# Opening of the first value phase: a smaller first load, Q11 of x split into three pieces, and the matching W11 layout, semaphores and opening matmuls

A Trainium2 kernel in raw Bass, reviewed for correctness before it was run.

## The reference

~~~python
import numpy as np
import jax
import jax.numpy as jnp
def _softmax(x, axis=-1):
    return jax.nn.softmax(x, axis=axis)
def _gelu(x):
    return jax.nn.gelu(x, approximate=True)
def _silu(x):
    return jax.nn.silu(x)
def _sigmoid(x):
    return jax.nn.sigmoid(x)
def _layernorm(x, axis=-1, eps=1e-05):
    m = jnp.mean(x, axis=axis, keepdims=True)
    v = jnp.var(x, axis=axis, keepdims=True)
    return (x - m) / jnp.sqrt(v + eps)
def _scatter_add(tgt, idx, src, axis=0):
    return tgt.at[idx].add(src)
def _segment_sum(src, seg, n):
    return jax.ops.segment_sum(src, seg, n)
kernel_name = 'mk_cond_resid_d1_seqx_r2_7f8ea8'
def setup_inputs(seed: int=0):
    np.random.seed(seed)
    _w = jnp.asarray
    def _rec_inputs():
        import jax
        import jax.numpy as jnp
        _rk = jax.random.key(seed)
        x = -5.722e-05 + 0.9998 * jax.random.normal(jax.random.fold_in(_rk, 1), (2, 2048, 512), jnp.float32)
        _lenS = 2048 - jax.random.randint(jax.random.fold_in(_rk, 7), (2,), 0, max(1, 2048 // 4) + 1, jnp.int32)
        _lenS2 = 2048 - jax.random.randint(jax.random.fold_in(_rk, 8), (2,), 0, max(1, 2048 // 4) + 1, jnp.int32)
        cond_1024 = -0.0142567 + 1.00875 * jax.random.normal(jax.random.fold_in(_rk, 11), (2, 512), jnp.float32)
        return (x, cond_1024)
    x, cond_1024 = _rec_inputs()
    def _L0_cond_setup():
        import jax, jax.numpy as jnp
        import numpy as np
        MODEL_DIM = 512
        NUM_HEADS = 16
        HEAD_DIM = MODEL_DIM // NUM_HEADS
        BATCH = 16
        KEY_LEN = 2048
        key = jax.random.key(seed)
        ks = jax.random.split(key, 10)
        u = lambda k, shape: jax.random.uniform(k, shape, jnp.float32, -0.5, 0.5)
        return {'hidden_states': jax.random.normal(ks[0], (BATCH, 1, MODEL_DIM), jnp.float32), 'key_value_states': jax.random.normal(ks[1], (BATCH, KEY_LEN, MODEL_DIM), jnp.float32), 'Wq': u(ks[2], (MODEL_DIM, MODEL_DIM)), 'bq': u(ks[3], (MODEL_DIM,)), 'Wk': u(ks[4], (MODEL_DIM, MODEL_DIM)), 'bk': u(ks[5], (MODEL_DIM,)), 'Wv': u(ks[6], (MODEL_DIM, MODEL_DIM)), 'bv': u(ks[7], (MODEL_DIM,)), 'Wo': u(ks[8], (MODEL_DIM, MODEL_DIM)), 'bo': u(ks[9], (MODEL_DIM,))}
    _L0_cond_all = _L0_cond_setup()
    _L0_cond_in = {k: v for k, v in _L0_cond_all.items() if k in ('Wq', 'bq', 'Wk', 'bk', 'Wv', 'bv', 'Wo', 'bo')}
    del _L0_cond_all
    return {'x': x, 'cond_1024': cond_1024, 'L0_cond_Wq': _L0_cond_in['Wq'], 'L0_cond_bq': _L0_cond_in['bq'], 'L0_cond_Wk': _L0_cond_in['Wk'], 'L0_cond_bk': _L0_cond_in['bk'], 'L0_cond_Wv': _L0_cond_in['Wv'], 'L0_cond_bv': _L0_cond_in['bv'], 'L0_cond_Wo': _L0_cond_in['Wo'], 'L0_cond_bo': _L0_cond_in['bo']}
def reference(x, cond_1024, L0_cond_Wq, L0_cond_bq, L0_cond_Wk, L0_cond_bk, L0_cond_Wv, L0_cond_bv, L0_cond_Wo, L0_cond_bo):
    import jax
    import jax.numpy as jnp
    def _L0_cond_ref(hidden_states, key_value_states, Wq, bq, Wk, bk, Wv, bv, Wo, bo):
        import jax, jax.numpy as jnp
        import numpy as np
        MODEL_DIM = 512
        NUM_HEADS = 16
        HEAD_DIM = MODEL_DIM // NUM_HEADS
        BATCH = 16
        KEY_LEN = 2048
        B, K = (key_value_states.shape[0], key_value_states.shape[1])
        H, Dh = (NUM_HEADS, HEAD_DIM)
        q = hidden_states @ Wq.T + bq
        k = key_value_states @ Wk.T + bk
        v = key_value_states @ Wv.T + bv
        q = q.reshape(B, 1, H, Dh).transpose(0, 2, 1, 3)
        k = k.reshape(B, K, H, Dh).transpose(0, 2, 1, 3)
        v = v.reshape(B, K, H, Dh).transpose(0, 2, 1, 3)
        q = q / jnp.sqrt(jnp.asarray(Dh, q.dtype))
        scores = jnp.einsum('bhqd,bhkd->bhqk', q, k)[:, :, 0, :]
        attn = jnp.clip(scores, 0.0, 1.0)
        context = attn[..., None] * v
        context = context.transpose(0, 2, 1, 3).reshape(B, K, H * Dh)
        output = context @ Wo.T + bo
        return output
    x = x + _L0_cond_ref(cond_1024[:, None, :], x, L0_cond_Wq, L0_cond_bq, L0_cond_Wk, L0_cond_bk, L0_cond_Wv, L0_cond_bv, L0_cond_Wo, L0_cond_bo)
    return x
_drawn_inputs = setup_inputs
def setup_inputs(seed=0):
    import zlib
    import numpy as np
    out = dict(_drawn_inputs(seed))
    spreads = {}
    factors = {'L0_cond_bo': 5.945}
    for name, (base, spread) in spreads.items():
        noise = np.random.default_rng([zlib.crc32(name.encode()), seed]).standard_normal(out[name].shape)
        drawn = base * np.exp(spread * noise) if base else spread * noise
        out[name] = jnp.asarray(drawn.astype(out[name].dtype))
    for name, factor in factors.items():
        out[name] = (out[name] * factor).astype(out[name].dtype)
    return out
~~~

## The kernel before

This version passed the check below.

Parts that the change does not touch are left out, as marked.

~~~python
from contextlib import ExitStack
import numpy as np
import concourse.bass as bass
from concourse import mybir
P = 128
BATCH = 2
LEN = 2048
D = 512
HEADS = 16
HEAD_DIM = D // HEADS
KT = D // P
MT = D // P
NT = D // P
ROWS = 512
SUPERS = 4
HALF = 2 * ROWS
WBLOCK = 2 * 256
WARM_UP = 9
SCALE = float(HEAD_DIM) ** -0.5
SIDE = P // 2
COPIES = SIDE // HEADS
C_SAME = 0
C_HEAD = C_SAME + P
C_ONE = C_HEAD + HEADS
C_COND = C_ONE + 2 * BATCH * HEADS
C_COLS = C_COND + KT * BATCH
C_ALL = C_COLS + 4 * MT
F32 = mybir.dt.float32
F32R = mybir.dt.float32r
ALU = mybir.AluOpType
ACT = mybir.ActivationFunctionType
B11, B21, T2, T1, T3, T4, B22 = range(7)
W11, W12, S2, S1, S3, W22, S4 = range(7)
W21 = S3
Q11, Q12, Q21, Q22 = range(4)
FIRST_PHASE_KINDS = (B11, B21, T3, B22)
VALUES, OUTPUTS = "values", "outputs"
PHASES = ((VALUES, 0), (VALUES, 1), (OUTPUTS, 0), (VALUES, 2), (OUTPUTS, 1), (VALUES, 3), (OUTPUTS, 2), (OUTPUTS, 3))
LAST = len(PHASES) - 1
VALUES_AT = [PHASES.index((VALUES, s)) for s in range(SUPERS)]
OUTPUTS_AT = [PHASES.index((OUTPUTS, s)) for s in range(SUPERS)]
LAST_PIECES = ((0, 0, ROWS), (1, 0, ROWS // 2), (1, ROWS // 2, ROWS // 2))
def made(kind, phase):
    return phase + (kind in FIRST_PHASE_KINDS)
def build(nc, first_t, w21_t, x_t, wv_t, wo_t, wq_t, wk_t, constants, out_t):
    with ExitStack() as ctx:
        def sb(name, shape, dtype=F32):
            return ctx.enter_context(nc.sbuf_tensor(name, shape, dtype))
        def sem(name):
            return ctx.enter_context(nc.semaphore(name))
        x_raw = sb("x_raw", [P, 4, HALF])
        x_sum = sb("x_sum", [P, HALF])
        work = [sb(f"work{n}", [P, 4, HALF]) for n in range(3)]
        form_hi = sb("form_hi", [P, 7, 2, ROWS], F32R)
        form_lo = sb("form_lo", [P, 7, 2, ROWS], F32R)
        wv_hi = sb("wv_hi", [P, 7, 2, 256], F32R)
        wv_lo = sb("wv_lo", [P, 7, 2, 256], F32R)
        wo_hi = sb("wo_hi", [P, 7, 2, 256], F32R)
# ... lines 59 to 65 left out
        q_sum = sb("q_sum", [P, MT, BATCH])
        q_heads = sb("q_heads", [P, MT, BATCH * HEADS])
        a_full = sb("a_full", [P, 6, BATCH * HEADS])
        bk_q = sb("bk_q", [P, MT, BATCH])
        c_score = sb("c_score", [P, BATCH])
        cond = const[:, C_COND:C_COND + KT * BATCH].rearrange("p (k b) -> p k b", k=KT)
        bq, bk, bv, bo = (const[:, C_COLS + n * MT:C_COLS + (n + 1) * MT] for n in range(4))
        warm = nc.const_aps.tensor(1.0, [P, ROWS], dtype=mybir.dt.bfloat16)
        cond_home, q_home = (of[:, S4, :, :].rearrange("p t n -> p (t n)") for of in (wo_hi, wo_lo))
        cond_parts = cond_home.rearrange("p (k n) -> p k n", k=KT)
        q_parts = q_home.rearrange("p (m n) -> p m n", m=MT)
        q_rows, a_rows = relu[:, 0, :], relu[:, 1, :]
        first_x = [work[1][:, k, 0:ROWS] for k in range(2)]
        w11_raw = work[1][:, 0:2, ROWS:ROWS + 256]
        w21_raw = x_sum[:, 0:WBLOCK].rearrange("p (k n) -> p k n", k=2)
        second_w = {form: x_raw[:, Q11, n * WBLOCK:(n + 1) * WBLOCK].rearrange("p (k n) -> p k n", k=2)
                    for n, form in enumerate((W12, W22))}
        wv_raw = {W11: w11_raw, W21: w21_raw, **second_w}
        wv_sums = work[1][:, 2:4, :]
        wo_raw, wo_sums = work[2][:, 0:2, :], work[2][:, 2:4, :]
        def wblock(raw, n):
            return raw.rearrange("p t (b n) -> p (t b) n", n=WBLOCK)[:, n, :]
        def wq_raw(k):
            return work[0][:, (Q12, Q22)[k // 2], k % 2 * ROWS:(k % 2 + 1) * ROWS]
        def wk_raw(m):
            return wblock(wo_sums, m)
        def qk_tile(of, k):
            return of[:, (T1, T2)[k // 2], k % 2, :]
        banks = [ctx.enter_context(nc.psum_tensor(name, [P, 2, ROWS], F32)) for name in ("bank_x", "bank_y", "bank_z")]
        score_bank = [ctx.enter_context(nc.psum_tensor(f"score_bank{h}", [P, ROWS], F32)) for h in range(2)]
# ... lines 96 to 101 left out
        def side(phase):
            return banks[1 - phase % 2]
        last_bank = banks[2]
        def last_piece(piece):
            j, row, width = LAST_PIECES[piece]
            return score_bank[0][:, 0:width] if piece == 2 else last_bank[:, j, row:row + width]
        first_loaded = [sem(f"first_loaded{n}") for n in range(2)]
        w21_loaded, wv_loaded = sem("w21_loaded"), sem("wv_loaded")
        wo_loaded = sem("wo_loaded")
        small_loaded = sem("small_loaded")
        wq_loaded = [sem(f"wq_loaded{h}") for h in range(2)]
        wk_loaded = [sem(f"wk_loaded{h}") for h in range(2)]
        x_loaded = [sem(f"x_loaded{q}") for q in range(4)]
        first_half_hi, first_half_lo = sem("first_half_hi"), sem("first_half_lo")
        x_t1_ready, x_t2_ready = sem("x_t1_ready"), sem("x_t2_ready")
        x_t3_ready, x_t4_ready = sem("x_t3_ready"), sem("x_t4_ready")
        residual_added = [sem(f"residual_added{q}") for q in range(4)]
        stored = [sem(f"stored{q}") for q in range(4)]
        wv_sum_ready = [sem(f"wv_sum_ready{n}") for n in range(4)]
        wo_sum_ready = [sem(f"wo_sum_ready{n}") for n in range(4)]
        wv_hi_ready = [sem(f"wv_hi_ready{form}") for form in range(7)]
        wv_lo_ready = [sem(f"wv_lo_ready{form}") for form in range(7)]
        wo_hi_ready = [sem(f"wo_hi_ready{form}") for form in range(7)]
        wo_lo_ready = [sem(f"wo_lo_ready{form}") for form in range(7)]
        wk_hi_ready, wk_lo_ready = sem("wk_hi_ready"), sem("wk_lo_ready")
        wq_hi_ready, wq_lo_ready = sem("wq_hi_ready"), sem("wq_lo_ready")
# ... lines 128 to 149 left out
        out21_ready = sem("out21_ready")
        def wait(eng, semaphore, count):
            if count > 0:
                eng.wait_ge(semaphore, count)
        def context_set(s):
            return work[s % 2]
# ... lines 156 to 178 left out
        def _(sp):
            def load_x(s, q):
                sp.dma_start(x_raw[:, q, :], x_t[s, q]).then_inc(x_loaded[q], 16)
            def reload_x(s, kind, q):
                before = VALUES_AT[s - 1]
                sp.wait_ge(hi_ready[kind], made(kind, before))
                sp.wait_ge(lo_ready[kind], made(kind, before))
                load_x(s, q)
            def next_x(s):
                if s > 1:
                    sp.wait_ge(lo_ready[T4], made(T4, VALUES_AT[s - 1]))
                else:
                    for n in (0, 2):
                        sp.wait_ge(wv_sum_ready[n], 1)
                    for form in second_w:
                        sp.wait_ge(wv_lo_ready[form], 1)
                reload_x(s, B11, Q11)
                reload_x(s, T3, Q12)
                reload_x(s, B22, Q22)
                reload_x(s, B21, Q21)
            def swap_scores(s, half):
                sp.wait_ge(score_copied, score_number(s, half) + 1)
                wait(sp, scores_summed, score_number(s, half) - 1)
                for to, of in ((0, SIDE), (SIDE, 0)):
                    sp.dma_start(score_others[to:to + SIDE, half, :],
                                 score_rows[of:of + SIDE, half, :]).then_inc(scores_swapped[half], 16)
            def store(s, q):
                sp.wait_ge(residual_added[q], 16 * (s + 1))
                sp.dma_start(out_t[s, q], output_set(s)[:, q, :]).then_inc(stored[q], 16)
            for k in range(2):
                sp.dma_start(work[1][:, k, 0:ROWS + 256], first_t[k]).then_inc(first_loaded[k], 16)
            sp.dma_start(x_sum[:, 0:WBLOCK], w21_t).then_inc(w21_loaded, 16)
            sp.dma_start(x_raw[:, Q11, :], wv_t).then_inc(wv_loaded, 16)
            load_x(0, Q21)
            sp.dma_start(const[:, :], constants).then_inc(small_loaded, 16)
            for h in range(2):
                sp.dma_start(work[0][:, (Q12, Q22)[h], :], wq_t[:, h, :]).then_inc(wq_loaded[h], 16)
            load_x(0, Q12)
            load_x(0, Q22)
            for h in range(2):
                sp.dma_start(wo_sums[:, h, :], wk_t[:, h, :]).then_inc(wk_loaded[h], 16)
            sp.dma_start(wo_raw.rearrange("p t n -> p (t n)"), wo_t.rearrange("p b n -> p (b n)")).then_inc(wo_loaded, 16)
            next_x(1)
            swap_scores(0, 0)
# ... lines 223 to 234 left out
            store(1, Q22)
            sp.wait_ge(hi_ready[T3], made(T3, VALUES_AT[3]))
            sp.wait_ge(lo_ready[T3], made(T3, VALUES_AT[3]))
            sp.dma_start(x_raw[:, Q12, :], x_t[3, Q12]).then_inc(x_loaded[Q12], 16)
            store(1, Q21)
            swap_scores(3, 0)
# ... lines 241 to 246 left out
            for q, ready, count in ((Q11, out11_added, LAST), (Q22, out22_added, LAST + 1)):
                sp.wait_ge(ready, count)
                sp.dma_start(out_t[3, q], output_set(3)[:, q, :]).then_inc(stored[q], 16)
            for j in range(2):
                sp.wait_ge(out21_ready, j + 1)
                sp.dma_start(out_t[3, Q21, :, j * ROWS:(j + 1) * ROWS],
                             output_set(3)[:, Q21, j * ROWS:(j + 1) * ROWS]).then_inc(stored[Q21], 16)
            for piece, (j, row, width) in enumerate(LAST_PIECES):
                at = slice(j * ROWS + row, j * ROWS + row + width)
                sp.wait_ge(out12_added, LAST + piece)
                sp.dma_start(out_t[3, Q12, :, at], output_set(3)[:, Q12, at]).then_inc(stored[Q12], 16)
            for q, count in ((Q11, SUPERS), (Q22, SUPERS), (Q21, SUPERS + 1), (Q12, SUPERS - 1 + len(LAST_PIECES))):
                sp.wait_ge(stored[q], 16 * count)
        @block.tensor
        def _(pe):
            def operand_ready(kind, phase):
                pe.wait_ge(hi_ready[kind], made(kind, phase))
                pe.wait_ge(lo_ready[kind], made(kind, phase))
            def product(phase, kind, form, bank, grows=False):
                what, s = PHASES[phase]
                operand_ready(kind, phase)
                w_hi, w_lo = (wv_hi, wv_lo) if what == VALUES else (wo_hi, wo_lo)
                if what == VALUES and phase == 1:
                    pe.wait_ge(wv_hi_ready[form], wv_count(form))
                    pe.wait_ge(wv_lo_ready[form], wv_count(form))
                if what == OUTPUTS and s == 0:
                    pe.wait_ge(wo_hi_ready[form], 1)
# ... lines 274 to 312 left out
            def scores(s, half):
# ... lines 314 to 326 left out
                return mm
            def first_product(bank, form, kind, first, last, between=None):
                terms = [(wv_hi, form_hi), (wv_hi, form_lo), (wv_lo, form_hi)]
                if kind == B21:
                    terms = [terms[0], terms[2], terms[1]]
                for w, y in terms:
                    pe.wait_ge((wv_lo_ready if w is wv_lo else wv_hi_ready)[form], 2 if form == W11 else 1)
                    pe.wait_ge((lo_ready if y is form_lo else hi_ready)[kind], 1)
                    for k in range(2):
                        for j in range(2):
                            mm = pe.matmul(bank[:, j, :], w[:, form, k, j * P:(j + 1) * P], y[:, kind, k, :],
                                           start=first and w is terms[0][0] and y is terms[0][1] and k == 0,
                                           stop=last and w is terms[2][0] and y is terms[2][1] and k == 1)
                            if last and w is terms[2][0] and y is terms[2][1] and k == 1:
                                mm.then_inc(first_done, 1)
                    if between and w is terms[0][0] and y is terms[0][1]:
                        between()
                return mm
            def opening_products():
                for bank, form in ((banks[0], W11), (banks[1], W21)):
                    for k in range(2):
                        for w, y in ((wv_hi, form_hi), (wv_lo, form_hi), (wv_hi, form_lo)):
                            pe.wait_ge((wv_lo_ready if w is wv_lo else wv_hi_ready)[form], k + 1 if form == W11 else 1)
                            if k == 0:
                                pe.wait_ge(first_half_lo if y is form_lo else first_half_hi, 1)
                            else:
                                pe.wait_ge((lo_ready if y is form_lo else hi_ready)[B11], 1)
                            for j in range(2):
                                pe.matmul(bank[:, j, :], w[:, form, k, j * P:(j + 1) * P], y[:, B11, k, :],
                                          start=k == 0 and w is wv_hi and y is form_hi, stop=False)
            def rows(out, vectors, hi_semaphore, lo_semaphore):
                pe.wait_ge(hi_semaphore, KT)
                for k in range(KT):
                    pe.matmul(out[:, :], vectors[:, k, :], qk_tile(form_hi, k), start=k == 0, stop=False)
                pe.wait_ge(lo_semaphore, KT)
                for k in range(KT):
                    mm = pe.matmul(out[:, :], vectors[:, k, :], qk_tile(form_lo, k), start=False, stop=k == KT - 1)
                return mm
            def last_pieces(kind, form, grows):
                operand_ready(kind, LAST)
                for piece, (j, row, width) in enumerate(LAST_PIECES):
                    at = slice(j * P, (j + 1) * P)
# ... lines 369 to 393 left out
            pe.wait_ge(first_out[Q11], 2)
            first_product(banks[0], W21, T3, True, False, between=score_weight_rows).then_inc(w21_done, 1)
            pe.wait_ge(q_ready, 2)
            pe.matmul(c_psum, const[:, C_SAME:C_SAME + P], bk_q[:, :, :], start=True, stop=True)
# ... lines 398 to 441 left out
        def _(act):
            def hi(kind, phase):
                what, s = PHASES[phase]
                if what == VALUES:
                    semaphore, count = {
                        B11: (x_loaded[Q11], loads(Q11, s)), B21: (x_loaded[Q21], loads(Q21, s)),
                        B22: (x_loaded[Q22], loads(Q22, s)),
                        T1: (x_t1_ready, s), T2: (x_t2_ready, s), T3: (x_t3_ready, s), T4: (x_t4_ready, s)}[kind]
                    act.wait_ge(semaphore, count)
                else:
                    semaphore = {B11: context_ready[Q11], B21: context_ready[Q21], B22: context_ready[Q22],
                                 T1: c_t1_ready, T2: c_t2_ready, T3: c_t3_ready, T4: c_t4_ready}[kind]
                    act.wait_ge(semaphore, s + 1)
                before, s_before = PHASES[phase - 1]
                if phase == 1 and kind in (T1, T2):
# ... lines 457 to 459 left out
                else:
                    wait(act, done[kind], 2 * (phase - 1))
                nc.scalar.copy(flat(form_hi, kind), raw(kind, phase)).then_inc(hi_ready[kind], 1)
            def home_free(phase, q):
                what, s = PHASES[phase]
                if what == VALUES and s == 1:
                    for ready in wv_sum_ready:
                        act.wait_ge(ready, 1)
                    if q in (Q11, Q12):
                        act.wait_ge(lo_ready[B11], 1)
                    for form, count in {Q11: ((W11, 2),), Q12: ((W11, 2),), Q21: ((S1, 1), (S2, 1)),
                                        Q22: ((S4, 1), (S3, wv_count(S3)))}[q]:
                        act.wait_ge(wv_lo_ready[form], count)
                elif (what == VALUES and s > 1) or (what == OUTPUTS and s == 3):
                    old = OUTPUTS_AT[s - 2] if what == VALUES else OUTPUTS_AT[2]
                    for kind in {Q11: (T4,), Q12: (T3,), Q21: (B21, T4), Q22: (B22, T2, T3)}[q]:
                        act.wait_ge(lo_ready[kind], made(kind, old))
                elif s == 0:
                    for ready in wo_sum_ready:
                        act.wait_ge(ready, 1)
                    for form in {Q11: (W11, W12), Q12: (W22,), Q21: (S1, S2), Q22: (S3, S4)}[q]:
                        act.wait_ge(wo_lo_ready[form], 1)
                else:
                    act.wait_ge(stored[q], 16 * s)
            def copy_out(phase, q, of, scale, semaphore, done_semaphore, done_count):
                what, s = PHASES[phase]
                bias = bv if what == VALUES else bo
                home_free(phase, q)
                for j in range(2):
                    act.wait_ge(done_semaphore, done_count + j + 1)
                    tile = 2 * (q in (Q21, Q22)) + j
                    nc.scalar.activation(result_set(phase)[:, q, j * ROWS:(j + 1) * ROWS], of[:, j, :], ACT.Identity,
                                         bias=bias[:, tile:tile + 1], scale=scale).then_inc(semaphore, 1)
            def copy_b11(phase):
                copy_out(phase, Q11, grown(phase), 1.0, b11_copied, done[B11], 2 * (phase - 1))
# ... lines 495 to 500 left out
            def copy_scores(s, half):
                act.wait_ge(score_done, score_number(s, half) + 1)
                wait(act, relu_ready, score_number(s, half) - 1)
                nc.scalar.copy(score_rows[:, half, :], score_bank[half][:, :]).then_inc(score_copied, 1)
            def relu_scores(s, half):
                act.wait_ge(scores_summed, score_number(s, half) + 1)
# ... lines 507 to 513 left out
            def first_hi(kind, q):
                act.wait_ge(x_loaded[q], 16)
                nc.scalar.copy(flat(form_hi, kind), x_raw[:, q, :]).then_inc(hi_ready[kind], 1)
            def w21_part():
                act.wait_ge(w21_loaded, 16)
                nc.scalar.copy(wv_hi[:, W21, :, :], w21_raw).then_inc(wv_hi_ready[W21], 1)
            def wv_part(form):
                act.wait_ge(wv_loaded, 16)
                nc.scalar.copy(wv_hi[:, form, :, :], second_w[form]).then_inc(wv_hi_ready[form], 1)
            def wv_sum_part(form, n):
                act.wait_ge(wv_sum_ready[n], 1)
                if form == S3:
                    act.wait_ge(w21_done, 1)
                nc.scalar.copy(flat(wv_hi, form), wblock(wv_sums, n)).then_inc(wv_hi_ready[form], 1)
            def first_values(q, bank, count):
                act.wait_ge(small_loaded, 16)
                if q in (Q12, Q22):
                    act.wait_ge(wq_lo_ready, KT)
                for j in range(2):
                    act.wait_ge(first_done, count + j + 1)
                    tile = 2 * (q in (Q21, Q22)) + j
                    nc.scalar.activation(context_set(0)[:, q, j * ROWS:(j + 1) * ROWS], bank[:, j, :], ACT.Identity,
                                         bias=bv[:, tile:tile + 1], scale=1.0).then_inc(first_out[q], 1)
            def first_half(k, semaphore):
                act.wait_ge(first_loaded[k], 16)
                nc.scalar.copy(form_hi[:, B11, k, :], first_x[k]).then_inc(semaphore, 1)
            def wq_part(k):
                act.wait_ge(wq_loaded[k // 2], 16)
                nc.scalar.copy(qk_tile(form_hi, k), wq_raw(k)).then_inc(wq_hi_ready, 1)
            def copy_q_rows():
                act.wait_ge(q_rows_done, 1)
                nc.scalar.copy(q_rows, q_rows_psum[:, :]).then_inc(q_rows_ready, 1)
            def copy_a_rows():
                act.wait_ge(a_rows_done, 1)
                nc.scalar.copy(a_rows, a_rows_psum[:, :]).then_inc(a_rows_ready, 1)
            def wk_part(m):
                act.wait_ge(wk_loaded[m // 2], 16)
                act.wait_ge(q_rows_done, 1)
                nc.scalar.copy(qk_tile(form_hi, m), wk_raw(m)).then_inc(wk_hi_ready, 1)
            def wo_part(form, n):
                act.wait_ge(wo_loaded, 16)
                nc.scalar.copy(flat(wo_hi, form), wblock(wo_raw, n)).then_inc(wo_hi_ready[form], 1)
            def wo_sum_part(form, n):
                act.wait_ge(wo_sum_ready[n], 1)
                if form == S4:
                    act.wait_ge(q_rows_done, 1)
                nc.scalar.copy(flat(wo_hi, form), wblock(wo_sums, n)).then_inc(wo_hi_ready[form], 1)
            first_half(0, first_half_hi)
            first_half(1, hi_ready[B11])
            w21_part()
            wv_part(W12)
            wv_part(W22)
            first_hi(B21, Q21)
            wv_sum_part(S1, 0)
            wq_part(0)
            wq_part(1)
            wv_sum_part(S2, 1)
            wq_part(2)
            wq_part(3)
            first_hi(T3, Q12)
            wv_sum_part(S4, 2)
# ... lines 575 to 686 left out
        def _(pool):
            def add_residual(s, q, semaphore, count):
                pool.wait_ge(semaphore, count)
                pool.dma_start(output_set(s)[:, q, :], x_t[s, q], accum_op=ALU.add).then_inc(residual_added[q], 16)
            nc.gpsimd.memset(cond_home.bitcast(F32), 0.0).then_inc(zeros_ready, 1)
            nc.gpsimd.memset(q_home.bitcast(F32), 0.0).then_inc(zeros_ready, 1)
# ... lines 693 to 701 left out
        def _(dve):
            def lo_part(to, of, hi):
                return nc.vector.tensor_tensor(to, of, hi.bitcast(F32), ALU.subtract)
            def lo(kind, phase):
                dve.wait_ge(hi_ready[kind], made(kind, phase))
                lo_part(flat(form_lo, kind), raw(kind, phase), flat(form_hi, kind)).then_inc(lo_ready[kind], 1)
            def sum_scores(s, half):
                dve.wait_ge(scores_swapped[half], 32 * (s + 1))
                nc.vector.tensor_tensor(score_rows[:, half, :], score_rows[:, half, :], score_others[:, half, :],
                                        ALU.add).then_inc(scores_summed, 1)
            def context(s, q):
                half = q in (Q12, Q22)
                phase = VALUES_AT[s]
                semaphore, count = {Q11: (out11_added, phase), Q21: (out21_copied, 2 * phase),
                                    Q12: (out12_added, phase), Q22: (out22_added, phase)}[q]
                if s == 0:
                    semaphore, count = first_out[q], 2
                dve.wait_ge(semaphore, count)
                dve.wait_ge(relu_ready, score_number(s, half) + 1)
                nc.vector.scalar_tensor_tensor(
                    out=pair(context_set(s), q), in0=relu[:, half:half + 1, :].to_broadcast([P, 2, ROWS]), scalar=1.0,
                    in1=pair(context_set(s), q), op0=ALU.min, op1=ALU.mult).then_inc(context_ready[q], 1)
            def add_out(phase, q, bank, kind, copied, semaphore):
                dve.wait_ge(done[kind], 2 * phase)
                dve.wait_ge(copied, 2 * phase)
                if phase == LAST:
                    dve.wait_ge(x_added[q], 1)
                to = pair(result_set(phase), q)
                nc.vector.tensor_tensor(to, bank[:, :, :], to, ALU.add).then_inc(semaphore, 1)
            def add_out11(phase):
                add_out(phase, Q11, side(phase), B21, b11_copied, out11_added)
# ... lines 733 to 736 left out
            def context_t1(phase):
                s = PHASES[phase][1]
                dve.wait_ge(hi_ready[B11], made(B11, phase))
                dve.wait_ge(context_ready[Q11], s + 1)
                dve.wait_ge(context_ready[Q12], s + 1)
# ... lines 742 to 749 left out
            def context_t2(phase):
                s = PHASES[phase][1]
                dve.wait_ge(hi_ready[T1], made(T1, phase))
                dve.wait_ge(c_t1_ready, s + 1)
                dve.wait_ge(context_ready[Q22], s + 1)
                blocks = context_set(s)
                nc.vector.tensor_tensor(blocks[:, Q11, :], blocks[:, Q11, :], blocks[:, Q22, :], ALU.add).then_inc(c_t2_ready, 1)
            def context_t4(phase):
                s = PHASES[phase][1]
                dve.wait_ge(hi_ready[T2], made(T2, phase))
                dve.wait_ge(c_t2_ready, s + 1)
                dve.wait_ge(context_ready[Q21], s + 1)
                blocks = context_set(s)
                nc.vector.tensor_tensor(blocks[:, Q11, :], blocks[:, Q11, :], blocks[:, Q21, :], ALU.add).then_inc(c_t4_ready, 1)
            def x_t1(phase):
# ... lines 765 to 767 left out
                if s == 1:
                    dve.wait_ge(wv_lo_ready[W21], 1)
                    dve.wait_ge(wv_sum_ready[0], 1)
                    dve.wait_ge(wv_sum_ready[3], 1)
# ... lines 772 to 777 left out
            def x_t2(phase):
                s = PHASES[phase][1]
                dve.wait_ge(hi_ready[T1], made(T1, phase))
                dve.wait_ge(x_t1_ready, s)
                dve.wait_ge(x_loaded[Q22], loads(Q22, s))
                nc.vector.tensor_tensor(x_sum[:, :], x_sum[:, :], x_raw[:, Q22, :], ALU.add).then_inc(x_t2_ready, 1)
            def x_t4(phase):
                s = PHASES[phase][1]
                dve.wait_ge(hi_ready[T2], made(T2, phase))
                dve.wait_ge(x_t2_ready, s)
                dve.wait_ge(x_loaded[Q21], loads(Q21, s))
# ... lines 789 to 795 left out
            def last_out21(j):
                dve.wait_ge(done[T4], 2 * LAST - 1 + j)
                at = slice(j * ROWS, (j + 1) * ROWS)
                nc.vector.scalar_tensor_tensor(
                    out=output_set(3)[:, Q21, at], in0=grown(LAST)[:, j, :], scalar=bo[:, 2 + j:3 + j],
                    in1=x_raw[:, Q21, at], op0=ALU.add, op1=ALU.add).then_inc(out21_ready, 1)
            def last_out22():
                dve.wait_ge(x_added[Q22], 1)
# ... lines 804 to 808 left out
                                        to[:, 0:split], ALU.add).then_inc(out22_added, 1)
                dve.wait_ge(done[T1], 2 * (LAST - 1) + apart + 1)
                nc.vector.tensor_tensor(to[:, split:], last_piece(apart), to[:, split:], ALU.add).then_inc(out22_added, 1)
            def last_out12(piece):
                dve.wait_ge(done[B22], 2 * (LAST - 1) + piece + 1)
                dve.wait_ge(x_added[Q12], 1)
                j, row, width = LAST_PIECES[piece]
                to = output_set(3)[:, Q12, j * ROWS + row:j * ROWS + row + width]
                nc.vector.tensor_tensor(to, last_piece(piece), to, ALU.add).then_inc(out12_added, 1)
            def first_lo(kind, q):
                dve.wait_ge(hi_ready[kind], 1)
                lo_part(flat(form_lo, kind), x_raw[:, q, :], flat(form_hi, kind)).then_inc(lo_ready[kind], 1)
            def first_half(k, semaphore, ready):
                dve.wait_ge(semaphore, 1)
                lo_part(form_lo[:, B11, k, :], first_x[k], form_hi[:, B11, k, :]).then_inc(ready, 1)
            def w11_hi(k):
                dve.wait_ge(first_loaded[k], 16)
                nc.vector.tensor_copy(wv_hi[:, W11, k, :], w11_raw[:, k, :]).then_inc(wv_hi_ready[W11], 1)
            def w11_part(k):
                dve.wait_ge(wv_hi_ready[W11], k + 1)
                lo_part(wv_lo[:, W11, k, :], w11_raw[:, k, :], wv_hi[:, W11, k, :]).then_inc(wv_lo_ready[W11], 1)
            def w21_part():
                dve.wait_ge(wv_hi_ready[W21], 1)
                lo_part(wv_lo[:, W21, :, :], w21_raw, wv_hi[:, W21, :, :]).then_inc(wv_lo_ready[W21], 1)
            def wv_part(form):
                dve.wait_ge(wv_hi_ready[form], 1)
                lo_part(wv_lo[:, form, :, :], second_w[form], wv_hi[:, form, :, :]).then_inc(wv_lo_ready[form], 1)
            def wv_sum_part(form, n):
                dve.wait_ge(wv_hi_ready[form], wv_count(form))
                lo_part(flat(wv_lo, form), wblock(wv_sums, n), flat(wv_hi, form)).then_inc(wv_lo_ready[form], 1)
            def wq_part(k):
                dve.wait_ge(wq_hi_ready, k + 1)
                lo_part(qk_tile(form_lo, k), wq_raw(k), qk_tile(form_hi, k)).then_inc(wq_lo_ready, 1)
            def wk_part(m):
                dve.wait_ge(q_rows_done, 1)
                dve.wait_ge(wk_hi_ready, m + 1)
                lo_part(qk_tile(form_lo, m), wk_raw(m), qk_tile(form_hi, m)).then_inc(wk_lo_ready, 1)
            def wo_part(form, n):
                dve.wait_ge(wo_hi_ready[form], 1)
                lo_part(flat(wo_lo, form), wblock(wo_raw, n), flat(wo_hi, form)).then_inc(wo_lo_ready[form], 1)
            def wo_sum_part(form, n):
                dve.wait_ge(wo_hi_ready[form], 1)
                if form == S4:
                    dve.wait_ge(a_rows_done, 1)
                lo_part(flat(wo_lo, form), wblock(wo_sums, n), flat(wo_hi, form)).then_inc(wo_lo_ready[form], 1)
            def split_cond():
                dve.wait_ge(small_loaded, 16)
                dve.wait_ge(zeros_ready, 4)
                nc.vector.tensor_copy(cond_parts[:, :, 0:BATCH], cond[:, :, :]).then_inc(cond_hi_ready, 1)
                dve.wait_ge(cond_hi_ready, 1)
                lo_part(cond_parts[:, :, BATCH:2 * BATCH], cond[:, :, :], cond_parts[:, :, 0:BATCH]).then_inc(cond_ready, 1)
            def scale_q():
                dve.wait_ge(q_done, 1)
# ... lines 862 to 888 left out
            def split_a(b):
# ... lines 890 to 897 left out
                dve.wait_ge(a_ready, 3 * b + 1)
                lo_part(rows(a_for_hi, SIDE), copies, rows(a_for_hi, 0)).then_inc(a_ready, 1)
            def sum_c():
                dve.wait_ge(a_done, 1)
                nc.vector.tensor_reduce(c_score[:, :], c_psum.rearrange("p m b -> p b m"), mybir.AxisListType.X,
                                        ALU.add).then_inc(c_ready, 1)
            def wv_sum(n):
# ... lines 905 to 909 left out
                for k in range(2):
                    dve.wait_ge(first_loaded[k], 16)
                sums = [wblock(wv_sums, m).rearrange("p (k n) -> p k n", k=2) for m in range(4)]
                a, b, op = ((wv_raw[W21], wv_raw[W22], ALU.subtract), (sums[0], wv_raw[W11], ALU.subtract),
                            (wv_raw[W12], sums[1], ALU.add), (wv_raw[W11], wv_raw[W21], ALU.subtract))[n]
                nc.vector.tensor_tensor(sums[n], a, b, op).then_inc(wv_sum_ready[n], 1)
            def wo_sum(n):
                dve.wait_ge(wo_loaded, 16)
                dve.wait_ge(wk_lo_ready, KT)
                if n in (1, 3):
                    dve.wait_ge(wo_sum_ready[n // 2], 1)
                a, b, op = ((wblock(wo_raw, 2), wblock(wo_raw, 3), ALU.subtract),
                            (wblock(wo_sums, 0), wblock(wo_raw, 0), ALU.subtract),
                            (wblock(wo_raw, 0), wblock(wo_raw, 2), ALU.subtract),
                            (wblock(wo_raw, 1), wblock(wo_sums, 1), ALU.add))[n]
                nc.vector.tensor_tensor(wblock(wo_sums, n), a, b, op).then_inc(wo_sum_ready[n], 1)
            w11_hi(0)
            w11_part(0)
            first_half(0, first_half_hi, first_half_lo)
            w11_hi(1)
            w11_part(1)
            first_half(1, hi_ready[B11], lo_ready[B11])
            w21_part()
            wv_part(W12)
            wv_part(W22)
            wv_sum(0)
            first_lo(B21, Q21)
            split_cond()
            wv_sum(1)
            wq_part(0)
            wq_part(1)
            wv_sum(2)
            wq_part(2)
            wq_part(3)
# ... lines 944 to 1115 left out
def kernel(x, cond_1024, L0_cond_Wq, L0_cond_bq, L0_cond_Wk, L0_cond_bk, L0_cond_Wv, L0_cond_bv, L0_cond_Wo,
           L0_cond_bo):
    import concourse.bacc as bacc
    from concourse.bass_utils import run_bass_kernel_spmd
    x, cond, Wq, bq, Wk, bk, Wv, bv, Wo, bo = (
        np.asarray(a) for a in (x, cond_1024, L0_cond_Wq, L0_cond_bq, L0_cond_Wk, L0_cond_bk, L0_cond_Wv,
                                L0_cond_bv, L0_cond_Wo, L0_cond_bo))
    def in_by_out(w):
        w = by_value_tile(w).reshape(P, MT, KT, P)
        return w.transpose(3, 2, 1, 0).reshape(P, KT, D)
    x_t = x.reshape(SUPERS, 2, ROWS, 2, 2, P).transpose(0, 3, 1, 5, 4, 2).reshape(SUPERS, 4, P, HALF)
    wv_blocks = in_blocks(in_by_out(Wv))
    laid = {
        "first_t": np.stack([np.concatenate([x_t[0, Q11, :, k * ROWS:(k + 1) * ROWS],
                                             wv_blocks[:, 0, k * 256:(k + 1) * 256]], axis=1) for k in range(2)]),
        "w21_t": wv_blocks[:, 2],
        "x_t": x_t,
        "wv_t": np.concatenate([wv_blocks[:, 1], wv_blocks[:, 3]], axis=1),
        "wo_t": in_blocks(by_value_tile(Wo.T)),
        "wq_t": in_by_out(Wq).reshape(P, 2, 2 * D),
        "wk_t": by_value_tile(Wk).reshape(P, 2, 2 * D),
        "constants": constant_columns(cond, np.stack([by_value_tile(bq), by_value_tile(bk), by_value_tile(bv),
                                                      bo.reshape(NT, P).T], axis=1)),
    }
    laid = {name: np.ascontiguousarray(a) for name, a in laid.items()}
    nc = bacc.Bacc("TRN2", target_bir_lowering=False, num_devices=1)
    ins = [nc.dram_tensor(name, a.shape, mybir.dt.from_np(a.dtype), kind="ExternalInput").ap()
           for name, a in laid.items()]
    out = nc.dram_tensor("out_t", (SUPERS, 4, P, HALF), F32, kind="ExternalOutput").ap()
# ... lines 1145 to 1149 left out
~~~

## The change

The change lets the first real matmuls start sooner. The first DMA now brings only 256 rows of x for k=0 plus the k=0 half of W11, and a second DMA brings the rest. The hi/lo split and the W11 products run over three pieces listed in `first_at`, which accumulate into the same two PSUM banks of `banks[0]`. The warm-up shrinks by one matmul to match the earlier start.

~~~diff
--- before.py
+++ after.py
@@ -14,9 +14,10 @@
 ROWS = 512
 SUPERS = 4
 HALF = 2 * ROWS
 WBLOCK = 2 * 256
-WARM_UP = 9
+WARM_UP = 8
+FIRST = 256
 SCALE = float(HEAD_DIM) ** -0.5
 SIDE = P // 2
 COPIES = SIDE // HEADS
 C_SAME = 0
@@ -41,9 +42,9 @@
 OUTPUTS_AT = [PHASES.index((OUTPUTS, s)) for s in range(SUPERS)]
 LAST_PIECES = ((0, 0, ROWS), (1, 0, ROWS // 2), (1, ROWS // 2, ROWS // 2))
 def made(kind, phase):
     return phase + (kind in FIRST_PHASE_KINDS)
-def build(nc, first_t, w21_t, x_t, wv_t, wo_t, wq_t, wk_t, constants, out_t):
+def build(nc, first_t, second_t, w21_t, x_t, wv_t, wo_t, wq_t, wk_t, constants, out_t):
     with ExitStack() as ctx:
         def sb(name, shape, dtype=F32):
             return ctx.enter_context(nc.sbuf_tensor(name, shape, dtype))
         def sem(name):
@@ -74,10 +75,13 @@
         cond_home, q_home = (of[:, S4, :, :].rearrange("p t n -> p (t n)") for of in (wo_hi, wo_lo))
         cond_parts = cond_home.rearrange("p (k n) -> p k n", k=KT)
         q_parts = q_home.rearrange("p (m n) -> p m n", m=MT)
         q_rows, a_rows = relu[:, 0, :], relu[:, 1, :]
-        first_x = [work[1][:, k, 0:ROWS] for k in range(2)]
-        w11_raw = work[1][:, 0:2, ROWS:ROWS + 256]
+        first_x = [work[1][:, 0, 0:FIRST], work[1][:, 1, 0:ROWS - FIRST], work[1][:, 1, ROWS - FIRST:HALF - FIRST]]
+        w11_first, w11_step = FIRST, 2 * HALF - 256 - FIRST
+        w11_raw = work[1][:, :, :].rearrange("p t n -> p (t n)")[:, w11_first:w11_first + 2 * w11_step].rearrange(
+            "p (k n) -> p k n", k=2)[:, :, 0:256]
+        first_at = [(0, slice(0, FIRST)), (0, slice(FIRST, ROWS)), (1, slice(0, ROWS))]
         w21_raw = x_sum[:, 0:WBLOCK].rearrange("p (k n) -> p k n", k=2)
         second_w = {form: x_raw[:, Q11, n * WBLOCK:(n + 1) * WBLOCK].rearrange("p (k n) -> p k n", k=2)
                     for n, form in enumerate((W12, W22))}
         wv_raw = {W11: w11_raw, W21: w21_raw, **second_w}
@@ -111,9 +115,9 @@
         small_loaded = sem("small_loaded")
         wq_loaded = [sem(f"wq_loaded{h}") for h in range(2)]
         wk_loaded = [sem(f"wk_loaded{h}") for h in range(2)]
         x_loaded = [sem(f"x_loaded{q}") for q in range(4)]
-        first_half_hi, first_half_lo = sem("first_half_hi"), sem("first_half_lo")
+        first_rows_hi, first_rows_lo = sem("first_rows_hi"), sem("first_rows_lo")
         x_t1_ready, x_t2_ready = sem("x_t1_ready"), sem("x_t2_ready")
         x_t3_ready, x_t4_ready = sem("x_t3_ready"), sem("x_t4_ready")
         residual_added = [sem(f"residual_added{q}") for q in range(4)]
         stored = [sem(f"stored{q}") for q in range(4)]
@@ -204,10 +208,10 @@
                                  score_rows[of:of + SIDE, half, :]).then_inc(scores_swapped[half], 16)
             def store(s, q):
                 sp.wait_ge(residual_added[q], 16 * (s + 1))
                 sp.dma_start(out_t[s, q], output_set(s)[:, q, :]).then_inc(stored[q], 16)
-            for k in range(2):
-                sp.dma_start(work[1][:, k, 0:ROWS + 256], first_t[k]).then_inc(first_loaded[k], 16)
+            sp.dma_start(work[1][:, 0, 0:FIRST + 256], first_t).then_inc(first_loaded[0], 16)
+            sp.dma_start(work[1][:, 1, :], second_t).then_inc(first_loaded[1], 16)
             sp.dma_start(x_sum[:, 0:WBLOCK], w21_t).then_inc(w21_loaded, 16)
             sp.dma_start(x_raw[:, Q11, :], wv_t).then_inc(wv_loaded, 16)
             load_x(0, Q21)
             sp.dma_start(const[:, :], constants).then_inc(small_loaded, 16)
@@ -342,19 +346,24 @@
                     if between and w is terms[0][0] and y is terms[0][1]:
                         between()
                 return mm
             def opening_products():
-                for bank, form in ((banks[0], W11), (banks[1], W21)):
-                    for k in range(2):
-                        for w, y in ((wv_hi, form_hi), (wv_lo, form_hi), (wv_hi, form_lo)):
-                            pe.wait_ge((wv_lo_ready if w is wv_lo else wv_hi_ready)[form], k + 1 if form == W11 else 1)
-                            if k == 0:
-                                pe.wait_ge(first_half_lo if y is form_lo else first_half_hi, 1)
-                            else:
-                                pe.wait_ge((lo_ready if y is form_lo else hi_ready)[B11], 1)
-                            for j in range(2):
-                                pe.matmul(bank[:, j, :], w[:, form, k, j * P:(j + 1) * P], y[:, B11, k, :],
-                                          start=k == 0 and w is wv_hi and y is form_hi, stop=False)
+                for piece, (k, at) in enumerate(first_at):
+                    for w, y in ((wv_hi, form_hi), (wv_lo, form_hi), (wv_hi, form_lo)):
+                        pe.wait_ge((wv_lo_ready if w is wv_lo else wv_hi_ready)[W11], k + 1)
+                        if k == 0:
+                            pe.wait_ge(first_rows_lo if y is form_lo else first_rows_hi, piece + 1)
+                        else:
+                            pe.wait_ge((lo_ready if y is form_lo else hi_ready)[B11], 1)
+                        for j in range(2):
+                            pe.matmul(banks[0][:, j, at], w[:, W11, k, j * P:(j + 1) * P], y[:, B11, k, at],
+                                      start=piece == 0 and w is wv_hi and y is form_hi, stop=False)
+                for k in range(2):
+                    for w, y in ((wv_hi, form_hi), (wv_lo, form_hi), (wv_hi, form_lo)):
+                        pe.wait_ge((wv_lo_ready if w is wv_lo else wv_hi_ready)[W21], 1)
+                        for j in range(2):
+                            pe.matmul(banks[1][:, j, :], w[:, W21, k, j * P:(j + 1) * P], y[:, B11, k, :],
+                                      start=k == 0 and w is wv_hi and y is form_hi, stop=False)
             def rows(out, vectors, hi_semaphore, lo_semaphore):
                 pe.wait_ge(hi_semaphore, KT)
                 for k in range(KT):
                     pe.matmul(out[:, :], vectors[:, k, :], qk_tile(form_hi, k), start=k == 0, stop=False)
@@ -533,11 +542,12 @@
                     act.wait_ge(first_done, count + j + 1)
                     tile = 2 * (q in (Q21, Q22)) + j
                     nc.scalar.activation(context_set(0)[:, q, j * ROWS:(j + 1) * ROWS], bank[:, j, :], ACT.Identity,
                                          bias=bv[:, tile:tile + 1], scale=1.0).then_inc(first_out[q], 1)
-            def first_half(k, semaphore):
-                act.wait_ge(first_loaded[k], 16)
-                nc.scalar.copy(form_hi[:, B11, k, :], first_x[k]).then_inc(semaphore, 1)
+            def first_rows(piece, semaphore):
+                act.wait_ge(first_loaded[piece > 0], 16)
+                k, at = first_at[piece]
+                nc.scalar.copy(form_hi[:, B11, k, at], first_x[piece]).then_inc(semaphore, 1)
             def wq_part(k):
                 act.wait_ge(wq_loaded[k // 2], 16)
                 nc.scalar.copy(qk_tile(form_hi, k), wq_raw(k)).then_inc(wq_hi_ready, 1)
             def copy_q_rows():
@@ -557,10 +567,11 @@
                 act.wait_ge(wo_sum_ready[n], 1)
                 if form == S4:
                     act.wait_ge(q_rows_done, 1)
                 nc.scalar.copy(flat(wo_hi, form), wblock(wo_sums, n)).then_inc(wo_hi_ready[form], 1)
-            first_half(0, first_half_hi)
-            first_half(1, hi_ready[B11])
+            first_rows(0, first_rows_hi)
+            first_rows(1, first_rows_hi)
+            first_rows(2, hi_ready[B11])
             w21_part()
             wv_part(W12)
             wv_part(W22)
             first_hi(B21, Q21)
@@ -817,11 +828,12 @@
                 nc.vector.tensor_tensor(to, last_piece(piece), to, ALU.add).then_inc(out12_added, 1)
             def first_lo(kind, q):
                 dve.wait_ge(hi_ready[kind], 1)
                 lo_part(flat(form_lo, kind), x_raw[:, q, :], flat(form_hi, kind)).then_inc(lo_ready[kind], 1)
-            def first_half(k, semaphore, ready):
-                dve.wait_ge(semaphore, 1)
-                lo_part(form_lo[:, B11, k, :], first_x[k], form_hi[:, B11, k, :]).then_inc(ready, 1)
+            def first_rows(piece, semaphore, count, ready):
+                dve.wait_ge(semaphore, count)
+                k, at = first_at[piece]
+                lo_part(form_lo[:, B11, k, at], first_x[piece], form_hi[:, B11, k, at]).then_inc(ready, 1)
             def w11_hi(k):
                 dve.wait_ge(first_loaded[k], 16)
                 nc.vector.tensor_copy(wv_hi[:, W11, k, :], w11_raw[:, k, :]).then_inc(wv_hi_ready[W11], 1)
             def w11_part(k):
@@ -924,12 +936,13 @@
                             (wblock(wo_raw, 1), wblock(wo_sums, 1), ALU.add))[n]
                 nc.vector.tensor_tensor(wblock(wo_sums, n), a, b, op).then_inc(wo_sum_ready[n], 1)
             w11_hi(0)
             w11_part(0)
-            first_half(0, first_half_hi, first_half_lo)
+            first_rows(0, first_rows_hi, 1, first_rows_lo)
             w11_hi(1)
+            first_rows(1, first_rows_hi, 2, first_rows_lo)
             w11_part(1)
-            first_half(1, hi_ready[B11], lo_ready[B11])
+            first_rows(2, hi_ready[B11], 1, lo_ready[B11])
             w21_part()
             wv_part(W12)
             wv_part(W22)
             wv_sum(0)
@@ -1125,10 +1138,10 @@
         return w.transpose(3, 2, 1, 0).reshape(P, KT, D)
     x_t = x.reshape(SUPERS, 2, ROWS, 2, 2, P).transpose(0, 3, 1, 5, 4, 2).reshape(SUPERS, 4, P, HALF)
     wv_blocks = in_blocks(in_by_out(Wv))
     laid = {
-        "first_t": np.stack([np.concatenate([x_t[0, Q11, :, k * ROWS:(k + 1) * ROWS],
-                                             wv_blocks[:, 0, k * 256:(k + 1) * 256]], axis=1) for k in range(2)]),
+        "first_t": np.concatenate([x_t[0, Q11, :, 0:FIRST], wv_blocks[:, 0, 0:256]], axis=1),
+        "second_t": np.concatenate([x_t[0, Q11, :, FIRST:], wv_blocks[:, 0, 256:]], axis=1),
         "w21_t": wv_blocks[:, 2],
         "x_t": x_t,
         "wv_t": np.concatenate([wv_blocks[:, 1], wv_blocks[:, 3]], axis=1),
         "wo_t": in_blocks(by_value_tile(Wo.T)),
~~~

## The check

The check is the build for the chip, then a run in the instruction-level simulator with its race detector on. The run must end, and the outputs must be finite and agree with the reference within bounds. The ways it can end:

A. it passes
B. a data race: two accesses to the same memory (SBUF, PSUM or DRAM) that nothing orders, a PSUM bank conflict among them
C. a semaphore race: a wait that different increments can meet, or an increment or clear that is not ordered with a wait and can change what the wait sees
D. deadlock or hang: instructions wait on each other for ever, whether the build finds the cycle, the simulator stops, or the run times out
E. NaN or inf turns up in an output or on the way
F. wrong values: finite, but they differ from the reference by more than the check allows
G. a read of memory that was never written or still holds another tile's data, or an access out of bounds
H. the build refuses the kernel: no space, an operand or instruction that the hardware rules do not allow, or a check of the builder such as low-precision accumulation
I. the chip stops the program with an error

## The review, before the run

**PSUM accumulation in `banks[0]` (least trusted place).** Each `banks[0][:, j, :]` is 512 fp32, one 2 KiB bank, and it is now filled in column pieces.
- The flag is `start=piece == 0 and w is wv_hi and y is form_hi`, so only columns 0:256 ever see a start. Columns 256:512 are first written by piece 1 with `start=False`.
- The Trainium skill's PSUM page says a starting matmul clears the written bits of the whole 2 KiB bank over the quadrants it writes. The output spans 128 partitions, so all four quadrants are cleared.
- Piece 1's first matmul therefore finds clear bits and overwrites; its next two add. Piece 2 (k=1, all 512 columns) adds everywhere.
- - On the chip, a start on piece 1 would have cleared piece 0's bits and lost its sum at piece 2, so the single start is the right form.
- What the bank held before does not matter, because piece 0's start clears its written bits.
- The risk is a simulator that clears less than the bank.

**Layout of `work[1]`.**
- `first_t` is 256+256 columns into row 0, columns 0:512. `second_t` is 768+256 = 1024 columns into row 1.
- The flat W11 halves are at 256 and 1024+768 = 1792. `w11_step` = 2048-256-256 = 1536, and 256+1536 = 1792.
- The slice ends at 256+3072 = 3328, inside 4096. The view keeps only 0:256 of each 1536, so it never touches `wv_sums` at 2048 and up.
- The columns of `x_t` are k*512+row. Pieces 0:256, 256:512 and 512:1024 match (0, 0:256), (0, 256:512) and (1, 0:512), and `first_x` has the same widths.
- No unwritten column is read: row 0, 512:1024 is unused until the context set takes over.

**Load ordering.** ACT waits `first_loaded[piece > 0]`: piece 0 on the first DMA, pieces 1 and 2 on the second. `w11_hi(k)` waits `first_loaded[k]`, and W11's k=1 half is in the second DMA. `wv_sum` waits both.

**Semaphore counts.**
- `first_rows_hi` gets two increments, both from ACT in order. DVE waits 1 and 2, PE waits `piece + 1`.
- `first_rows_lo` gets two increments from DVE in order, with the same PE waits.
- `hi_ready[B11]` and `lo_ready[B11]` still get exactly one increment each, from piece 2, so later `made(B11, phase)` counts stand.
- PE waits `k + 1` on W11 hi and lo: 1, 1, 2.
- In the W21 loop the waits on x disappear. PE has by then waited for `first_rows_*` at 2 and B11 hi and lo at 1, which cover all three pieces.

**Deadlock.** ACT's three copies need only DMAs. DVE's new order needs ACT's copies, DMAs and its own earlier increments. Neither waits on PE here.

**Reuse of `work[1]` by super 1.** `home_free` waits every `wv_sum_ready`, `lo_ready[B11]`, and `wv_lo_ready[W11]` at 2 before writing Q11 or Q12. All DVE reads of both rows, the three `first_rows` included, come no later than those increments. The last `lo_ready[B11]` increment still stands behind earlier pieces on the same in-order engine, as it did with two halves. Reads by `wv_sum(1)` and `wv_sum(3)` are covered by `wv_sum_ready`.

**Reuse of `form_hi[B11]` and `form_lo[B11]`.** The opening products keep their place at the head of PE's stream, so later PE completions that guard rewrites still cover them.

**Arguments and shapes.** The dict order `first_t, second_t, w21_t, x_t, ...` matches the new signature. The `wv_blocks` last dimension is 512, since `w21_t` fills `x_sum[:, 0:WBLOCK]`, so `256:` gives 256 columns. Moving and output slices agree at 256, 256 and 512, and each output stays in one bank.

**Numerics.** Every output column gets the same six terms in the same order, so rounding is unchanged.

**Not visible.** The warm-up loop and a few skipped lines. A leftover use of the removed `first_half_*` semaphores there would fail the build, but all visible uses are replaced.

Chances: A 91%, B 2%, C 1%, D 1%, E 1%, F 2%, G 0.5%, H 1%, I 0.5%.

Forecast: A

## The result

The version passed the check. It also gave the right result on a Trainium2 chip.

## An earlier try

An earlier version of this change gave wrong values:

~~~text
output 0 (2, 2048, 512): relative error 1.290e+00 (under 2e-2 is asked for); farthest at (0, 431, 428): 287.435302734375 for 39.98822784423828
~~~

From that version to this one:

~~~diff
--- before.py
+++ after.py
@@ -71,19 +71,19 @@
         c_score = sb("c_score", [P, BATCH])
         cond = const[:, C_COND:C_COND + KT * BATCH].rearrange("p (k b) -> p k b", k=KT)
         bq, bk, bv, bo = (const[:, C_COLS + n * MT:C_COLS + (n + 1) * MT] for n in range(4))
         warm = nc.const_aps.tensor(1.0, [P, ROWS], dtype=mybir.dt.bfloat16)
         cond_home, q_home = (of[:, S4, :, :].rearrange("p t n -> p (t n)") for of in (wo_hi, wo_lo))
         cond_parts = cond_home.rearrange("p (k n) -> p k n", k=KT)
         q_parts = q_home.rearrange("p (m n) -> p m n", m=MT)
         q_rows, a_rows = relu[:, 0, :], relu[:, 1, :]
         first_x = [work[1][:, 0, 0:FIRST], work[1][:, 1, 0:ROWS - FIRST], work[1][:, 1, ROWS - FIRST:HALF - FIRST]]
-        w11_first, w11_step = FIRST, 2 * HALF - FIRST - 256 - FIRST
+        w11_first, w11_step = FIRST, 2 * HALF - 256 - FIRST
         w11_raw = work[1][:, :, :].rearrange("p t n -> p (t n)")[:, w11_first:w11_first + 2 * w11_step].rearrange(
             "p (k n) -> p k n", k=2)[:, :, 0:256]
         first_at = [(0, slice(0, FIRST)), (0, slice(FIRST, ROWS)), (1, slice(0, ROWS))]
         w21_raw = x_sum[:, 0:WBLOCK].rearrange("p (k n) -> p k n", k=2)
         second_w = {form: x_raw[:, Q11, n * WBLOCK:(n + 1) * WBLOCK].rearrange("p (k n) -> p k n", k=2)
                     for n, form in enumerate((W12, W22))}
         wv_raw = {W11: w11_raw, W21: w21_raw, **second_w}
         wv_sums = work[1][:, 2:4, :]
         wo_raw, wo_sums = work[2][:, 0:2, :], work[2][:, 2:4, :]
~~~

## Why

**The W11 view over `work[1]`.** The earlier try decides this place. The two versions differ only in `w11_step`.
- Now the step is `2 * HALF - 256 - FIRST` = 2048-256-256 = 1536. The k=1 half starts at 256+1536 = 1792, which is row 1, column 768. `second_t` fills row 1 with 768 columns of x and then `wv_blocks[:, 0, 256:]`, so 768 is where the weights begin.
- The earlier try subtracted `FIRST` twice: 2048-256-256-256 = 1280. The k=1 half then started at 256+1280 = 1536, which is row 1, column 512.
- Columns 512:768 of row 1 lie inside `first_x[2]`, which is 256:768. The kernel therefore took x values for half of W11.

That slip caused only wrong values. The slice stayed in bounds (256+2560 = 2816 of 4096). The bytes had been written by the same `second_t` load, and `w11_hi(1)` waits `first_loaded[1]` for it. The bad half also entered `wv_sum(1)` and `wv_sum(3)`, which read `wv_raw[W11]`. The run reported a relative error of 1.290e+00.

**The start flag in `banks[0]`.** The flag is `start=piece == 0 and w is wv_hi and y is form_hi`, once for each j, and each j is one 2 KiB bank. By the Trainium skill's PSUM page, a starting matmul clears the written bits of the whole bank over the quadrants it writes.
- Piece 0 starts on columns 0:256 with 128 output partitions, so all four quadrants of the bank are cleared.
- Piece 1's first matmul finds clear bits in 256:512 and overwrites. Its later terms add.
- Piece 2 covers all 512 columns and adds.

A start on piece 1 as well would have cleared the bits of columns 0:256. On the chip, piece 2 would then have overwritten the k=0 sum there (not run). The passing run shows that the single start gives right sums.

**Semaphores on the split of x.** `first_rows_hi` rises twice from ACT and `first_rows_lo` twice from DVE, each in program order. PE waits `piece + 1`. Piece 2 alone raises `hi_ready[B11]` and `lo_ready[B11]`, once each, so the later `made(B11, phase)` counts keep their meaning. Had piece 1 raised `hi_ready[B11]` too, every later count on it could have been met one increment early (not run).

**W21 without waits on x.** The second loop waits only for the weights. PE has by then waited for both `first_rows_*` semaphores at 2 and for B11 hi and lo at 1, so all of `form_hi` and `form_lo` for B11 is ready.

**Load order.** `act.wait_ge(first_loaded[piece > 0], 16)` puts pieces 1 and 2 behind the second DMA. Waiting on `first_loaded[k]` instead would have let piece 1 (k=0, but held in row 1) be read before its load had landed (not run).

**Reuse by the next context.** `home_free` waits for every `wv_sum_ready`, and for Q11 and Q12 also for `lo_ready[B11]` and `wv_lo_ready[W11]` at 2. DVE issues its three `first_rows` in order and the last raises `lo_ready[B11]`.

**Not settled.** No run isolates the start flag, the dropped waits or the reuse order. The passing run shows that they work together. The warm-up code is left out above, and no timing is shown, so nothing tells whether the opening became faster.

## On a chip

A simulator pass leaves open whether the silicon clears the written bits of the whole bank from a start that covers half its columns; the Trainium skill's PSUM page reports that as measured on trn2. The version also gave the right result on a Trainium2 chip, though a right result does not by itself try every timing of the engines.

## The review in hindsight

The forecast was right. Two steps carried it. The first is the address arithmetic: "`w11_step` = 2048-256-256 = 1536, and 256+1536 = 1792", checked against 1024+768 = 1792 on the DMA side. That sum separates this version from the earlier try, whose 1280 would have failed the comparison at once.

The second is the PSUM argument that one start clears the whole bank, so columns 256:512 are overwritten by piece 1 without a start of their own. The review also worked out why a second start would lose piece 0's sum on the chip.

One ranking is open to question. The review called the PSUM start the place of least trust, while the only failure shown came from the layout view, which it listed second.

## What to carry to other kernels

When a load is repacked, compute the flat offset of each piece twice, once from the DMA's source layout and once from the view that reads it, and compare the numbers. A wrong stride that lands on other loaded data can be in bounds, written and ordered; here it was, so it came out only as wrong values. When one PSUM bank is filled in column pieces that cover the same partitions and are later added to, set the start flag only on the first matmul of that accumulation in the bank, because a start clears the written bits of the whole bank over the quadrants it writes.
